# A change to a kernel

A Trainium2 kernel in Tile for eight cores. Each change is traced through the code before it is run; then its result is given, and at the end why.

## The inputs

From the reference program:

~~~python
kernel_name = 'mk_recurrent_d1_jaxref_r8_7c90e2'
~~~

The reference program's inputs, by name, type and shape, before any split over the cores:

~~~text
L0_attn_x: bfloat16 [4, 1024, 256]
L0_attn_q_w: bfloat16 [256, 256]
L0_attn_q_b: bfloat16 [256]
L0_attn_k_w: bfloat16 [256, 256]
L0_attn_k_b: bfloat16 [256]
L0_attn_v_w: bfloat16 [256, 256]
L0_attn_v_b: bfloat16 [256]
L0_attn_o_w: bfloat16 [256, 256]
L0_attn_o_b: bfloat16 [256]
L0_ffn_gate_w: bfloat16 [256, 8]
L0_ffn_fc1_w: bfloat16 [8, 256, 256]
L0_ffn_fc1_b: bfloat16 [8, 256]
L0_ffn_fc2_w: bfloat16 [8, 256, 256]
L0_ffn_fc2_b: bfloat16 [8, 256]
L0_ffn_alpha: bfloat16 [8]
~~~

## The kernel

This version passes the check below. Parts that the changes do not touch are left out, as marked.

~~~python
from contextlib import ExitStack
import concourse.bass as bass
from concourse import mybir
F32 = mybir.dt.float32
BF16 = mybir.dt.bfloat16
U32 = mybir.dt.uint32
ACTF = mybir.ActivationFunctionType
ALU = mybir.AluOpType
ENG = mybir.EngineType
AX = mybir.AxisListType
SHIFT = 25.0
HI = 75.0
LO = 68.0
EPS = 1e-5
def input_shard_spec():
    return {"L0_attn_x": (("core_a", "core_b"), None, None)}
def kernel(tc, ins, outs):
    nc = tc.nc
    out = outs[0]
    x = ins["L0_attn_x"]
    with ExitStack() as st:
        st.enter_context(nc.allow_low_precision(reason="bf16 operands, fp32 accumulation"))
        st.enter_context(nc.allow_non_contiguous_dma(reason="small bias loads"))
        sb = st.enter_context(tc.sbuf_pool(name="sb", bufs=1))
# ... lines 25 to 27 left out
        big = st.enter_context(tc.psum_pool(name="big", bufs=3))
        sm = st.enter_context(tc.psum_pool(name="sm", bufs=1))
        dram = st.enter_context(tc.tile_pool(name="dr", bufs=1, space=bass.MemoryType.DRAM))
# ... lines 31 to 33 left out
        xa = sb.tile([128, 8, 256], BF16, name="xa")
        wnat = {n: sb.tile([128, 2, 256], BF16, name=f"w{n}n") for n in "qkvo"}
        qraw = sb.tile([1, 4, 4, 16], BF16, name="qraw")
        kraw = sb.tile([1, 4, 4, 16], BF16, name="kraw")
        vcol = sb.tile([128, 2], BF16, name="vcol")
        obraw = sb.tile([1, 256], BF16, name="obraw")
        qA = sb.tile([128, 4, 4, 32], BF16, name="qA")
        kA = sb.tile([128, 4, 4, 32], BF16, name="kA")
        qR = sb.tile([128, 128], BF16, name="qR")
        kR = sb.tile([128, 128], BF16, name="kR")
        gwt = sb.tile([128, 2, 8], BF16, name="gwt")
        f1 = sb.tile([128, 8, 2, 256], BF16, name="f1")
        f2 = sb.tile([128, 8, 2, 256], BF16, name="f2")
        fb1 = sb.tile([128, 8, 2], BF16, name="fb1")
        alp = sb.tile([128, 8], BF16, name="alp")
# ... lines 49 to 61 left out
        epst = sb.tile([128, 1], F32, name="epst")
        nc.vector.memset(epst[:], EPS)
        dum = sb.tile([128, 1], F32, name="dum")
# ... lines 65 to 80 left out
        )
        def iota(ap, pat, base=0, cm=0):
            nc.gpsimd.iota(ap, pat, base=base, channel_multiplier=cm,
                           allow_small_or_imprecise_dtypes=True)
        pidx = sb.tile([128, 1], F32, name="pidx")
        idc = sb.tile([128, 128], F32, name="idc")
        jlo = sb.tile([128, 128], F32, name="jlo")
        irow = sb.tile([33, 128], F32, name="irow")
        thr = sb.tile([128, 1], F32, name="thr")
        par = sb.tile([128, 8], F32, name="par")
        hsrc = sb.tile([128, 2], F32, name="hsrc")
        wqT = sb.tile([128, 2, 16, 32], BF16, name="wqT")
        wkT = sb.tile([128, 2, 16, 32], BF16, name="wkT")
        VA = sb.tile([128, 8, 16, 32], BF16, name="VA")
        ones = sb.tile([128, 128], BF16, name="ones")
        cmb = sb.tile([128, 4, 32], BF16, name="cmb")
        cT = sb.tile([128, 4, 128], BF16, name="cT")
        fb2 = sb.tile([128, 256], BF16, name="fb2")
        obr = sb.tile([128, 256], BF16, name="obr")
        ident = sb.tile([128, 128], BF16, name="ident")
        hv = sb.tile([128, 1], F32, name="hv")
        perm = sb.tile([128, 128], BF16, name="perm")
        mA = sb.tile([128, 2, 128], BF16, name="mA")
        mB = sb.tile([128, 2, 64], BF16, name="mB")
        iota(pidx[:], [[0, 1]], cm=1)
        iota(idc[:], [[1, 128]])
        iota(jlo[:, 0:64], [[2, 64]])
# ... lines 108 to 111 left out
        warmt = sb.tile([128, 512], BF16, name="warmt")
# ... lines 113 to 131 left out
        for g in range(4):
            iota(thr[32 * g : 32 * g + 32, :], [[0, 1]], cm=4)
        iota(par[:], [[1, 8]])
        nc.gpsimd.memset(ones[:], 1.0)
        nc.gpsimd.memset(cmb[:], 0.0)
        nc.gpsimd.memset(cT[:], 0.0)
        nc.gpsimd.memset(fb2[:], 0.0)
        nc.gpsimd.memset(obr[:], 0.0)
        every = sb.tile([128, 4, 8, 256], BF16, name="every")
# ... lines 141 to 145 left out
        xo = sb.tile([128, 4, 256], BF16, name="xo")
# ... lines 147 to 175 left out
        def mask_consts():
            for b in range(2):
                thb = sb.tile([128, 1], F32, name=f"thb{b}")
                nc.vector.tensor_scalar(out=thb[:], in0=thr[:], scalar1=2.0 * b, scalar2=hv[:],
                                        op0=ALU.add, op1=ALU.add)
                nc.vector.tensor_scalar(out=mB[:, b, :], in0=jlo[:, 0:64], scalar1=thb[:],
                                        scalar2=None, op0=ALU.is_equal)
                nc.vector.tensor_scalar(out=mA[:, b, :], in0=jlo[:], scalar1=thb[:],
                                        scalar2=-1.0e30, op0=ALU.is_gt, op1=ALU.mult)
        sel = sb.tile([128, 2, 32], BF16, name="sel")
        inv = sb.tile([128, 4, 4, 2], F32, name="inv")
        lov = sb.tile([128, 4], F32, name="lov")
        mN = sb.tile([128, 2, 128], BF16, name="mN")
        mpad = sb.tile([128, 4, 4, 32], BF16, name="mpad")
        gm = sb.tile([128, 4, 4], F32, name="gm")
        mx0 = sb.tile([128, 2, 4, 4], F32, name="mx0")
        mx11 = sb.tile([128, 2, 4, 4], F32, name="mx11")
        gsqs = {}
        def guard_memsets():
            nc.gpsimd.memset(sel[:], 0.0)
            for g in range(4):
                nc.gpsimd.memset(sel[32 * g : 32 * g + 32, 0, g : g + 1], 1.0)
            nc.gpsimd.memset(inv[:], 0.0)
            for t in range(1, 4):
                for J in range(2 * t + 2):
                    if (t, J) != (1, 1):
                        lim = HI + SHIFT + max(0, 256 * t - 128 * J - 127)
                        nc.gpsimd.memset(inv[:, t, J // 2, J % 2 : J % 2 + 1], 1.0 / (lim * lim))
            nc.gpsimd.memset(lov[:, 0:1], 0.0)
            nc.gpsimd.memset(lov[:, 1:4], 1.0 / (LO - SHIFT))
            nc.gpsimd.memset(mpad[:], 0.0)
        def guard_consts():
            d1 = sb.tile([128, 2], F32, name="gd1")
            tok = sb.tile([128, 2], F32, name="tok")
            nc.vector.tensor_scalar(out=d1[:, 0:1], in0=thr[:], scalar1=4.0, scalar2=None,
                                    op0=ALU.is_ge)
            nc.vector.tensor_scalar(out=d1[:, 1:2], in0=thr[:], scalar1=64.0, scalar2=d1[:, 0:1],
                                    op0=ALU.is_le, op1=ALU.mult)
            nc.vector.tensor_scalar(out=sel[:, 0], in0=sel[:, 0], scalar1=d1[:, 1:2], scalar2=None,
                                    op0=ALU.mult)
            nc.vector.tensor_scalar(out=sel[:, 1], in0=sel[:, 0], scalar1=-1.0, scalar2=None,
                                    op0=ALU.mult)
            nc.vector.tensor_scalar(out=tok[:, 0:1], in0=pidx[:], scalar1=2.0, scalar2=hv[:],
                                    op0=ALU.mult, op1=ALU.add)
            nc.vector.tensor_scalar(out=tok[:, 1:2], in0=tok[:, 0:1], scalar1=-128.0, scalar2=None,
                                    op0=ALU.add)
            for b in range(2):
                nc.vector.tensor_scalar(out=mN[:, b, :], in0=jlo[:], scalar1=tok[:, b : b + 1],
                                        scalar2=-1.0e30, op0=ALU.is_gt, op1=ALU.mult)
        def guard_sq(t):
            gsq = gsqs[t] = sb.tile([128, 4, 512], BF16, name=f"gsq{t}")
            js = slice(2 * t, 2 * t + 2)
            q = QT[:, :, js, :].rearrange("p t j c -> p t (j c)")
            e = nc.gpsimd
            e.tensor_tensor(out=gsq[:, :, 0:256], in0=q, in1=q, op=ALU.mult)
            e.tensor_tensor(out=gsq[:, :, 256:384], in0=KT[t][:], in1=KT[t][:], op=ALU.mult)
            for j in range(2):
                e.tensor_tensor(
                    out=gsq[:, :, 384 + 64 * j : 448 + 64 * j], in0=QT[:, :, 2 * t + j, 0:64],
                    in1=KT[t][:, :, 64 * j : 64 * j + 64], op=ALU.mult)
        def guard_pe(t):
            gp = sm.tile([128, 4, 128], F32, name="oacc", tag="oacc")
            for s_, a, b in ((0, 0, 3), (1, 3, 4)):
                for T in range(4):
                    nc.tensor.matmul(
                        out=gp[32 * T : 32 * T + 32, a:b, :], lhsT=sel[:, s_, :],
                        rhs=gsqs[t][:, T, 128 * a : 128 * b], start=s_ == 0, stop=True,
                        tile_position=(0, 32 * T), skip_group_check=True)
            nc.vector.tensor_reduce(out=gm[:, t, :], in_=gp[:], axis=AX.X, op=ALU.max)
        def guard_flag():
            cs = sb.tile([128, 38], F32, name="cs")
            c4 = cs[:, 0:32].rearrange("p (t c j) -> p t c j", t=4, c=4)
            bc = [128, 4, 4, 2]
            nc.vector.tensor_tensor(
                out=c4, in0=gm[:, :, 2:3].unsqueeze(3).to_broadcast(bc),
                in1=gm[:, :, 0:2].unsqueeze(1).to_broadcast(bc), op=ALU.mult)
            nc.vector.tensor_tensor(out=c4, in0=c4, in1=inv[:], op=ALU.mult)
            nc.vector.tensor_tensor(out=cs[:, 32:36], in0=gm[:, :, 3], in1=lov[:], op=ALU.mult)
            nc.vector.tensor_reduce(out=cs[:, 36:37], in_=cs[:, 0:36], axis=AX.X, op=ALU.max)
            nc.vector.tensor_reduce(out=cs[:, 37:38], in_=mx11[:, 1], axis=AX.XY, op=ALU.max)
            nc.vector.tensor_scalar(out=cs[:, 37:38], in0=cs[:, 37:38], scalar1=HI + 128.0,
                                    scalar2=None, op0=ALU.is_gt)
            vio = sb.tile([128, 1], BF16, name="vio")
            nc.vector.tensor_scalar(out=vio[:], in0=cs[:, 36:37], scalar1=1.0,
                                    scalar2=cs[:, 37:38], op0=ALU.is_gt, op1=ALU.add)
            fp = sm.tile([1, 1], F32, name="oacc", tag="oacc")
            nc.tensor.matmul(out=fp[:], lhsT=vio[:], rhs=ones[:, 0:1], start=True, stop=True)
            f = sb.tile([1, 1], U32, name="flag")
            nc.vector.tensor_scalar(out=f[:], in0=fp[:], scalar1=1.0, scalar2=None, op0=ALU.min)
            return f
        def max_half(t, J, gp, mx):
            s_ = big.tile([128, 2, 512], F32, name="big", tag="big")
            for T in range(4):
                for g2 in range(2):
                    g = 2 * gp + g2
                    nc.tensor.matmul(
                        out=s_[:, g2, 128 * T : 128 * T + 128],
                        lhsT=KT[t][32 * g : 32 * g + 32, T, :],
                        rhs=QT[32 * g : 32 * g + 32, T, J, :], start=T == 0,
                        stop=T == 3 and J < 2 * t, tile_position=(32 * g, 0),
                        skip_group_check=True)
            if J >= 2 * t:
                for g2 in range(2):
                    nc.tensor.matmul(
                        out=s_[:, g2, :].rearrange("p (t c) -> p t c", t=4), lhsT=ident[:],
                        rhs=mN[:, J - 2 * t, :].unsqueeze(1).to_broadcast([128, 4, 128]),
                        start=False, stop=True, skip_group_check=True)
            nc.vector.tensor_reduce(
                out=mx[:, J, 2 * gp : 2 * gp + 2, :],
                in_=s_[:].rearrange("p g (t c) -> p g t c", t=4), axis=AX.X, op=ALU.max)
        def max_apply(t, mx, kp):
            m = mx[:, 0]
            if t:
                nc.vector.tensor_scalar(out=m, in0=m, scalar1=-256.0 * t, scalar2=None, op0=ALU.add)
            for J in range(1, 2 * t + 2):
                nc.vector.scalar_tensor_tensor(out=m, in0=mx[:, J], scalar=128.0 * J - 256.0 * t,
                                               in1=m, op0=ALU.add, op1=ALU.max)
            nc.vector.tensor_scalar(out=mpad[:, :, :, 18].rearrange("p t g -> p g t"), in0=m,
                                    scalar1=-1.0, scalar2=None, op0=ALU.mult)
            for T in range(4):
                nc.tensor.matmul(out=kp[:, T, :], lhsT=mpad[:, T].rearrange("p g d -> p (g d)"),
                                 rhs=ident[:], start=True, stop=True)
            nc.vector.tensor_tensor(out=KT[t][:], in0=KT[t][:], in1=kp, op=ALU.add)
        def true_max(t):
            nb = 2 * t + 2
            mx = sb.tile([128, nb, 4, 4], F32, name=f"mx{t}")
            for g in range(4):
                for T in range(4):
                    for J in range(0, nb, 4):
                        n = min(4, nb - J)
                        s_ = sm.tile([128, n, 128], F32, name="oacc", tag="oacc")
                        nc.tensor.matmul(
                            out=s_[:], lhsT=KT[t][32 * g : 32 * g + 32, T, :],
                            rhs=QT[32 * g : 32 * g + 32, T, J : J + n, :], start=True, stop=True,
                            tile_position=(32 * g, 0))
                        if J + n == nb:
                            nc.vector.tensor_tensor(out=s_[:, n - 2 : n, :], in0=s_[:, n - 2 : n, :],
                                                    in1=mN[:], op=ALU.add)
                        nc.vector.tensor_reduce(out=mx[:, J : J + n, g, T], in_=s_[:], axis=AX.X,
                                                op=ALU.max)
            kp = sm.tile([128, 4, 128], F32, name="oacc", tag="oacc")
            max_apply(t, mx, kp[:])
        def if_flag(f):
            rv = nc.values_load(f[0:1, 0:1], engines=[ENG.PE, ENG.DVE], min_val=0, max_val=1)
            with tc.If(rv == 1):
                for t in (1, 2, 3):
                    true_max(t)
        CQ = sb.tile([128, 4, 128], F32, name="CQ")
        CK = sb.tile([128, 4, 128], F32, name="CK")
        def cq_ck():
            for A, r, C, tag in ((qA, qR, CQ, "mm"), (kA, kR, CK, "oacc")):
                cp = sm.tile([128, 4, 128], F32, name=tag, tag=tag)
# ... lines 328 to 331 left out
        wvT = sb.tile([128, 2, 256], BF16, name="wvT")
        woT = sb.tile([128, 2, 256], BF16, name="woT")
        def wtrans(n):
            tag = "mm" if n in "qo" else "oacc"
            ps = sm.tile([128, 2, 256], BF16, name=tag, tag=tag)
            for oc in range(2):
                for kc in range(2):
                    nc.tensor.transpose(
                        out=ps[:, kc, oc * 128 : (oc + 1) * 128],
                        in_=wnat[n][:, oc, kc * 128 : (kc + 1) * 128],
                        identity=ident[:],
                    )
            return ps
        def wev(n, ps):
            if n in "qk":
                nc.scalar.activation(
                    out=(wqT if n == "q" else wkT)[:, :, :, 1:17],
                    in_=ps[:].rearrange("p c (h d) -> p c h d", d=16),
                    func=ACTF.Copy, scale=1.0 if n == "q" else 0.25,
                )
            else:
                nc.scalar.activation(out=(wvT if n == "v" else woT)[:], in_=ps[:], func=ACTF.Copy)
        def fold_bias():
            bp = sm.tile([1, 256], F32, name="mm", tag="mm")
            for kc in range(2):
                nc.tensor.matmul(out=bp[:], lhsT=vcol[:, kc : kc + 1], rhs=woT[:, kc, :],
                                 start=kc == 0, stop=kc == 1)
            nc.vector.tensor_tensor(out=obr[0:1, :], in0=bp[:], in1=obraw[:], op=ALU.add)
        xn = sb.tile([128, 8, 256], BF16, name="xn")
        xnT = sb.tile([128, 2, 8, 128], BF16, name="xnT")
        QT = sb.tile([128, 4, 8, 128], BF16, name="QT")
        KT = [sb.tile([128, 4, 128], BF16, name=f"KT{t}") for t in range(4)]
        lnb = {}
        mvs = sb.tile([128, 8, 2], F32, name="mvs")
        def ln_stats(t):
            st6 = lnp.tile([128, 2, 6], F32, name="st6")
            mv = mvs[:, 2 * t : 2 * t + 2, :]
            rs = lnp.tile([128, 2], F32, name="rs")
# ... lines 370 to 383 left out
        def trans(t):
            ps = big.tile([128, 2, 2, 128], F32, name="big", tag="big")
            for kc in range(2):
                for i in range(2):
                    nc.tensor.matmul(
                        out=ps[:, kc, i, :], lhsT=xn[:, 2 * t + i, kc * 128 : (kc + 1) * 128],
                        rhs=perm[:], start=True, stop=True,
                    )
            nc.scalar.activation(out=xnT[:, :, 2 * t : 2 * t + 2, :], in_=ps[:], func=ACTF.Copy)
        qps = {}
        kvs = {}
        def q_mm(t):
            qp = qps[t] = big.tile([128, 4, 256], F32, name="big", tag="big")
            for T in range(4):
                for kc in range(2):
                    nc.tensor.matmul(
                        out=qp[:, T, :], lhsT=wqT[:, kc, 4 * T : 4 * T + 4, :],
                        rhs=xnT[:, kc, 2 * t : 2 * t + 2, :], start=kc == 0, stop=kc == 1,
                    )
        def q_ev(t):
            nc.vector.tensor_tensor(
                out=QT[:, :, 2 * t : 2 * t + 2, :],
                in0=qps[t][:].rearrange("p t (j c) -> p t j c", j=2),
                in1=CQ[:].unsqueeze(2).to_broadcast([128, 4, 2, 128]), op=ALU.add)
        def kv_mm(t):
            kv = kvs[t] = big.tile([128, 2, 512], F32, name="big", tag="big")
            kp = kv[:, 0].rearrange("p (t c) -> p t c", t=4)
            for T in range(4):
                for kc in range(2):
                    nc.tensor.matmul(
                        out=kp[:, T, :], lhsT=wkT[:, kc, 4 * T : 4 * T + 4, :],
                        rhs=xnT[:, kc, 2 * t : 2 * t + 2, 0:64], start=kc == 0, stop=kc == 1,
                    )
            vp = kv[:, 1].rearrange("p (j c) -> p j c", j=2)
            for i in range(2):
                for kc in range(2):
                    nc.tensor.matmul(
                        out=vp[:, i, :], lhsT=xnT[:, kc, 2 * t + i, :], rhs=wvT[:, kc, :],
                        start=kc == 0, stop=kc == 1,
                    )
        def k_ev(t):
            nc.vector.tensor_tensor(
                out=KT[t][:], in0=kvs[t][:, 0].rearrange("p (t c) -> p t c", t=4),
                in1=CK[:], op=ALU.add)
        def v_ev(t):
            nc.scalar.activation(
                out=VA[:, 2 * t : 2 * t + 2, :, 1:17],
                in_=kvs[t][:, 1].rearrange("p (j h d) -> p j h d", j=2, d=16), func=ACTF.Copy)
        def warm(n):
            wp = big.tile([128, 2, 512], F32, name="big", tag="big")
            for i in range(n):
                nc.tensor.matmul(out=wp[:, 0, :], lhsT=warmt[:, 0:128], rhs=warmt[:],
                                 start=True, stop=True)
        xoT = sb.tile([128, 2, 512], BF16, name="xoT")
        G = sb.tile([128, 8, 512], BF16, name="G")
        fb1f = sb.tile([128, 8, 2], F32, name="fb1f")
        def router_pe():
            ps = big.tile([128, 2, 512], F32, name="big", tag="big")
            for kc in range(2):
                for J in range(8):
                    nc.tensor.matmul(
                        out=ps[:, kc, 64 * J : 64 * J + 64],
                        lhsT=xa[:, J, kc * 128 : (kc + 1) * 128], rhs=perm[:, 0:64],
                        start=True, stop=True)
            nc.scalar.activation(out=xoT[:], in_=ps[:], func=ACTF.Copy)
        def router_lg():
            lgp = sm.tile([128, 5, 8], F32, name="mm", tag="mm")
# ... lines 451 to 458 left out
        def gelu_table():
            nc.scalar.activation(out=dum[:], in_=epst[:], func=ACTF.Gelu)
        def fb1c():
            nc.vector.tensor_copy(out=fb1f[:], in_=fb1[:])
        def router_stats():
            mh = sb.tile([128, 2, 8, 2], BF16, name="mh")
            nc.vector.tensor_copy(out=mh[:, 0], in_=mvs[:])
            nc.vector.tensor_tensor(out=mh[:, 1], in0=mvs[:], in1=mh[:, 0], op=ALU.subtract)
            sp = sm.tile([128, 4, 2], F32, name="oacc", tag="oacc")
            mhv = mh[:].rearrange("p s (t b) f -> p s b t f", b=2)
            for s_ in range(2):
                for b in range(2):
                    nc.tensor.matmul(
                        out=sp[64 * b : 64 * b + 64], lhsT=perm[:, 0:64], rhs=mhv[:, s_, b],
                        start=s_ == 0, stop=s_ == 1, tile_position=(0, 64 * b),
                        skip_group_check=True)
            mv2 = sb.tile([128, 4, 2], F32, name="mv2")
            rs2 = sb.tile([128, 4], F32, name="rs2")
            nc.vector.tensor_copy(out=mv2[:], in_=sp[:])
            nc.scalar.activation(out=rs2[:], in_=mv2[:, :, 1], func=ACTF.Sqrt, bias=epst[:])
            return mv2, rs2
        def router_dve(lgp, rst):
            mv2, rs2 = rst
            gs = sb.tile([128, 8], F32, name="gs")
            nc.vector.tensor_copy(out=gs[:], in_=lgp[:, 4, :])
            lg = sb.tile([128, 4, 8], F32, name="lg")
            nmg = sb.tile([128, 4, 8], F32, name="nmg")
            bc = [128, 4, 8]
            nc.vector.reciprocal(out=rs2[:], in_=rs2[:])
            nc.vector.tensor_tensor(out=nmg[:], in0=gs[:].unsqueeze(1).to_broadcast(bc),
                                    in1=mv2[:, :, 0:1].to_broadcast(bc), op=ALU.mult)
            nc.vector.tensor_tensor(out=lg[:], in0=lgp[:, 0:4, :], in1=nmg[:], op=ALU.subtract)
            return lg, rs2, bc
        def router_dve1(r):
            lg, rs2, bc = r
            nc.vector.tensor_tensor(out=lg[:], in0=lg[:],
                                    in1=rs2[:].unsqueeze(2).to_broadcast(bc), op=ALU.mult)
            mx = sb.tile([128, 4, 8], F32, name="mx")
            mi = sb.tile([128, 4, 8], U32, name="mi")
            for t in range(4):
                nc.vector.max(out=mx[:, t, :], in_=lg[:, t, :])
            for t in range(4):
                nc.vector.max_index(out=mi[:, t, :], in_max=mx[:, t, :], in_values=lg[:, t, :])
            mif = sb.tile([128, 4, 2], F32, name="mif")
            nc.vector.tensor_copy(out=mif[:], in_=mi[:, :, 0:2])
            dl = sb.tile([128, 4], F32, name="dl")
            ex = sb.tile([128, 4], F32, name="ex")
            w12 = sb.tile([128, 4, 2], F32, name="w12")
            nc.vector.tensor_tensor(out=dl[:], in0=mx[:, :, 1], in1=mx[:, :, 0], op=ALU.subtract)
            oh = sb.tile([128, 4, 2, 8], F32, name="oh")
            bc4 = [128, 4, 2, 8]
            nc.vector.tensor_tensor(
                out=oh[:], in0=par[:].unsqueeze(1).unsqueeze(1).to_broadcast(bc4),
                in1=mif[:].unsqueeze(3).to_broadcast(bc4), op=ALU.is_equal)
            return lg, oh, dl, ex, w12, bc, bc4
        def router_exp(r):
            nc.scalar.activation(out=r[3][:], in_=r[2][:], func=ACTF.Tanh, scale=0.5)
        def router_dve2(r):
            lg, oh, dl, ex, w12, bc, bc4 = r
            for k in range(2):
                nc.vector.tensor_scalar(out=w12[:, :, k], in0=ex[:], scalar1=k - 0.5, scalar2=0.5,
                                        op0=ALU.mult, op1=ALU.add)
            nc.vector.tensor_tensor(out=oh[:], in0=oh[:],
                                    in1=w12[:].unsqueeze(3).to_broadcast(bc4), op=ALU.mult)
            nc.vector.tensor_tensor(out=lg[:], in0=oh[:, :, 0, :], in1=oh[:, :, 1, :], op=ALU.add)
            nc.vector.tensor_tensor(out=cmb[:, :, 0:8], in0=lg[:],
                                    in1=alp[:].unsqueeze(1).to_broadcast(bc), op=ALU.mult)
        def router_out():
            cps = sm.tile([32, 4, 128], BF16, name="mm", tag="mm")
            for t in range(4):
                nc.tensor.transpose(out=cps[:, t, :], in_=cmb[:, t, :], identity=ident[:])
            nc.vector.tensor_copy(out=cT[0:32], in_=cps[:])
            cd = dram.tile([8, 512], BF16, name="cd")
            nc.sync.dma_start(out=cd[:], in_=cT[0:8].rearrange("p t c -> p (t c)"))
            for e in range(0, 8, 4):
                nc.sync.dma_start(out=G[:, e : e + 4], in_=cd[e : e + 4, :].partition_broadcast(128))
        hT = sb.tile([128, 8, 2, 512], BF16, name="hT")
        def ffn1(e):
            hp = big.tile([128, 2, 512], F32, name="big", tag="big")
            for ic in range(2):
                for kc in range(2):
                    nc.tensor.matmul(
                        out=hp[:, ic, :], lhsT=f1[:, e, kc, ic * 128 : (ic + 1) * 128],
                        rhs=xnT[:, kc, :, 0:64], start=kc == 0, stop=kc == 1,
                    )
            for ic in range(2):
                nc.scalar.activation(out=hT[:, e, ic, :], in_=hp[:, ic, :], func=ACTF.Gelu,
                                     bias=fb1f[:, e, ic : ic + 1])
        def hmul(e):
            (nc.gpsimd if e >= 6 else nc.vector).tensor_tensor(
                out=hT[:, e], in0=hT[:, e], in1=G[:, e].unsqueeze(1).to_broadcast([128, 2, 512]),
                op=ALU.mult)
        gt = sb.tile([128, 4, 256], F32, name="gt")
        def ffn2(a):
            box = {}
            def first(i):
                if i == 0:
                    box["fp"] = sm.tile([128, 2, 256], F32, name="mm", tag="mm")
                nc.tensor.matmul(out=box["fp"][:, i, :], lhsT=cT[:, 2 * a + i, :], rhs=fb2[:],
                                 start=i == 0, stop=False, skip_group_check=True)
            def mid(i, e, ic):
                c = 128 * (2 * a + i)
                nc.tensor.matmul(
                    out=box["fp"][:, i, :], lhsT=hT[:, e, ic, c : c + 128], rhs=f2[:, e, ic, :],
                    start=False, stop=e == 7 and ic == 1, skip_group_check=True)
            def last():
                th = wk.tile([128, 2, 256], F32, name="th")
                nc.scalar.activation(out=th[:], in_=box["fp"][:], func=ACTF.Tanh, scale=0.5)
                nc.vector.scalar_tensor_tensor(out=gt[:, 2 * a : 2 * a + 2, :], in0=th[:],
                                               scalar=1.0, in1=box["fp"][:], op0=ALU.add,
                                               op1=ALU.mult)
            l = [lambda i=i: first(i) for i in range(2)]
            for e in range(8):
                for ic in range(2):
                    for i in range(2):
                        l.append(lambda i=i, e=e, ic=ic: mid(i, e, ic))
            l.append(last)
            return l
# ... lines 577 to 579 left out
        def qk_exp(t, J):
# ... lines 581 to 584 left out
            P = pb.tile([128, 4, 4, 128], BF16, name="P")
            Ps[t, J] = P
            for gp in range(2):
                s = big.tile([128, 2, 512], F32, name="big", tag="big")
# ... lines 589 to 598 left out
                if J >= 2 * t:
                    for b in range(2):
                        for g2 in range(2):
                            g = 2 * gp + g2
                            nc.tensor.matmul(
                                out=s[:, g2, 0 : 4 * w].rearrange(
                                    "p (t c) -> p t c", t=4)[:, :, 0:64],
                                lhsT=mA[32 * g : 32 * g + 32, b, :],
                                rhs=mB[32 * g : 32 * g + 32, b, :].unsqueeze(1).to_broadcast(
                                    [32, 4, 64]),
                                start=False, stop=b == 1,
                                tile_position=(32 * g, 0), skip_group_check=True,
                            )
# ... lines 612 to 615 left out
        def pv(t, J):
            if J == 0:
                oaccs[t] = sm.tile([128, 4, 128], F32, name="oacc", tag="oacc")
            P = Ps.pop((t, J))
            lo = 64 if J == 2 * t + 1 else 0
            for T in range(4):
                for g in range(4):
                    nc.tensor.matmul(
                        out=oaccs[t][32 * g : 32 * g + 32, T, lo:128],
                        lhsT=VA[:, J, 4 * T + g, :], rhs=P[:, g, T, lo:128],
                        start=J == 0 and T == 0, stop=J == 2 * t + 1,
                        tile_position=(0, 32 * g), skip_group_check=True)
        def ev_o(t):
            os_ = wk.tile([128, 4, 128], BF16, name="os")
            nc.vector.tensor_copy(out=os_[:], in_=oaccs[t][:])
            return os_
        def norm(os_, tag):
            tp = sm.tile([128, 4, 4, 32], BF16, name=tag, tag=tag)
# ... lines 634 to 636 left out
            rc = wk.tile([128, 4, 4, 1], F32, name="rc")
            nc.vector.reciprocal(out=rc[:], in_=tp[:, :, :, 0:1])
            at = wk.tile([128, 16, 16], BF16, name="at")
# ... lines 640 to 643 left out
        def trans_o(t, at, tag):
            aps = sm.tile([128, 2, 128], BF16, name=tag, tag=tag)
# ... lines 646 to 649 left out
            aTs[t] = sb.tile([128, 2, 128], BF16, name=f"aT{t}")
            nc.vector.tensor_copy(out=aTs[t][:], in_=aps[:])
        def final(t, n, k):
            sp = sm.tile([128, n, 256], F32, name="mm", tag="mm")
            for i in range(n):
                nc.tensor.matmul(out=sp[:, i, :], lhsT=ones[:], rhs=obr[:], start=i == 0,
                                 stop=False, skip_group_check=True)
                for kc in range(2):
                    nc.tensor.matmul(out=sp[:, i, :], lhsT=aTs[t + i][:, kc, :], rhs=woT[:, kc, :],
                                     start=False, stop=kc == 1, skip_group_check=True)
            ts = slice(t, t + n)
            v = wk.tile([128, n, 256], F32, name="v")
            nc.vector.scalar_tensor_tensor(out=v[:], in0=gt[:, ts, :], scalar=0.5, in1=sp[:],
                                           op0=ALU.mult, op1=ALU.mult)
            ot = sb.tile([128, n, 256], BF16, name=f"ot{t}")
            nc.vector.tensor_tensor(out=ot[:], in0=v[:], in1=xo[:, ts, :], op=ALU.add)
            ev = every[:, ts] if n == 1 else every[:, ts].rearrange("p t r d -> p r t d")
            src = ot[:, 0, :] if n == 1 else ot[:]
            inc = 0
            for i in range(n):
                inc += cc.remote_dma_broadcast_einops(
                    every[:, t + i], ot[:, i, :], remote_sem=cc.sems[k],
                    repeat="R p f -> S p R f")
            cc.wait_inc(cc.sems[k], inc, acquire=[every[:, ts]])
            orr = out[:, :, :].rearrange("b (t p h) d -> t p b (h d)", t=4, p=128, h=2)
            for i in range(n):
                nc.sync.dma_start(
                    out=orr[t + i], in_=every[:, t + i].rearrange("p (b h) d -> p b (h d)", h=2))
# ... lines 678 to 713 left out
        guard_sq(1)
        router_pe()
        rst = router_stats()
        trans(3)
        v_ev(1)
# ... lines 719 to 725 left out
        router_exp(rr)
        kv_mm(2)
        k_ev(2)
        v_ev(2)
        guard_sq(2)
        router_dve2(rr)
        ffn1(1)
        router_out()
        q_mm(3)
        q_ev(3)
        guard_consts()
        ffn1(2)
        kv_mm(3)
        k_ev(3)
        v_ev(3)
        guard_sq(3)
        max_half(1, 1, 0, mx11)
        ffn1(3)
        guard_pe(0)
        max_half(1, 1, 1, mx11)
        po = wtrans("o")
        wev("o", po)
        ffn1(4)
        guard_pe(1)
        fold_bias()
        ffn1(5)
        guard_pe(2)
        ffn1(6)
        hmul(6)
        guard_pe(3)
        ffn1(7)
        fA = guard_flag()
        hmul(7)
        for e in range(2):
            hmul(e)
        fa, fb = ffn2(1), ffn2(0)
        def fill(l, n):
            for _ in range(min(n, len(l))):
                l.pop(0)()
        fill(fa, 8)
        if_flag(fA)
        for e in range(2, 6):
            hmul(e)
        units = [(t, J) for t in (2, 3, 1, 0) for J in range(2 * t + 2)]
        pieces = [(0, J, gp, mx0) for J in range(2) for gp in range(2)]
        nfill = {0: 5, 1: 7, 2: 7, 3: 7, 4: 9, 6: 8, 7: 9, 8: 9, 9: 9}
        pend = []
        done = {}
        todo = []
        for k, (t, J) in enumerate(units):
            qk_exp(t, J)
            pend.append((t, J))
            fill(fa if k < 5 else fb, nfill.get(k, 0))
            if k >= 11 and todo:
# ... lines 780 to 786 left out
                    def n_(tt=tt):
                        done[tt] = norm(done[tt], "mm")
# ... lines 789 to 793 left out
            if 10 <= k < 14:
                max_half(*pieces.pop(0))
            if k == 15:
                kp = big.tile([128, 4, 128], F32, name="big", tag="big")
# ... lines 798 to 802 left out
        at = norm(os_, "oacc")
# ... lines 804 to 806 left out
~~~

## The check

Each version is built for the chip and then run in the instruction-level simulator with its race detector on. The run must end, and the outputs must be finite and agree with the reference within bounds. A version can fail by a data race, a semaphore race, a deadlock, NaN or inf, wrong values, a read of memory that it has not written, or a refusal by the build. The simulator fills memory that was never written with NaN and refuses most reads of bytes that still belong to an earlier tile. Tile gives a tile its slot at its first write; tiles of one tag take their slots in the order in which the code first writes them, while other ready work may be reordered; a deadlock over slots is found when the kernel is built.

## Change 1, to the kernel above

~~~diff
--- before.py
+++ after.py
@@ -100,8 +100,9 @@
         ident = sb.tile([128, 128], BF16, name="ident")
         hv = sb.tile([128, 1], F32, name="hv")
         perm = sb.tile([128, 128], BF16, name="perm")
-        mA = sb.tile([128, 2, 128], BF16, name="mA")
-        mB = sb.tile([128, 2, 64], BF16, name="mB")
+        mA = sb.tile([128, 128], BF16, name="mA")
+        eye = sb.tile([128, 2, 128], BF16, name="eye")
+        r64 = sb.tile([128, 2], F32, name="r64")
         iota(pidx[:], [[0, 1]], cm=1)
         iota(idc[:], [[1, 128]])
         iota(jlo[:, 0:64], [[2, 64]])
@@ -131,6 +132,8 @@
         nc.gpsimd.memset(VA[:, :, :, 17:32], 0.0)
         for g in range(4):
             iota(thr[32 * g : 32 * g + 32, :], [[0, 1]], cm=4)
+        for g in range(2):
+            iota(r64[64 * g : 64 * g + 64, :], [[64, 2]], cm=1)
         iota(par[:], [[1, 8]])
         nc.gpsimd.memset(ones[:], 1.0)
         nc.gpsimd.memset(cmb[:], 0.0)
@@ -175,38 +178,37 @@
                                     scalar2=None, op0=ALU.mult)
         def mask_consts():
             for b in range(2):
-                thb = sb.tile([128, 1], F32, name=f"thb{b}")
-                nc.vector.tensor_scalar(out=thb[:], in0=thr[:], scalar1=2.0 * b, scalar2=hv[:],
-                                        op0=ALU.add, op1=ALU.add)
-                nc.vector.tensor_scalar(out=mB[:, b, :], in0=jlo[:, 0:64], scalar1=thb[:],
+                nc.vector.tensor_scalar(out=eye[:, b, :], in0=idc[:], scalar1=r64[:, b : b + 1],
                                         scalar2=None, op0=ALU.is_equal)
-                nc.vector.tensor_scalar(out=mA[:, b, :], in0=jlo[:], scalar1=thb[:],
-                                        scalar2=-1.0e30, op0=ALU.is_gt, op1=ALU.mult)
+            th2 = sb.tile([128, 1], F32, name="th2")
+            nc.vector.tensor_scalar(out=th2[:], in0=r64[:, 0:1], scalar1=2.0, scalar2=hv[:],
+                                    op0=ALU.mult, op1=ALU.add)
+            nc.vector.tensor_scalar(out=mA[:], in0=jlo[:], scalar1=th2[:], scalar2=-1.0e30,
+                                    op0=ALU.is_gt, op1=ALU.mult)
         sel = sb.tile([128, 2, 32], BF16, name="sel")
-        inv = sb.tile([128, 4, 4, 2], F32, name="inv")
-        lov = sb.tile([128, 4], F32, name="lov")
+        inv = sb.tile([128, 4, 2, 8], F32, name="inv")
+        lov = sb.tile([128, 4, 2], F32, name="lov")
         mN = sb.tile([128, 2, 128], BF16, name="mN")
         mpad = sb.tile([128, 4, 4, 32], BF16, name="mpad")
-        gm = sb.tile([128, 4, 4], F32, name="gm")
+        gm = sb.tile([128, 4, 8], F32, name="gm")
         mx0 = sb.tile([128, 2, 4, 4], F32, name="mx0")
-        mx11 = sb.tile([128, 2, 4, 4], F32, name="mx11")
+        mx11 = sb.tile([128, 2], F32, name="mx11")
         gsqs = {}
         def guard_memsets():
             nc.gpsimd.memset(sel[:], 0.0)
             for g in range(4):
                 nc.gpsimd.memset(sel[32 * g : 32 * g + 32, 0, g : g + 1], 1.0)
             nc.gpsimd.memset(inv[:], 0.0)
-            for t in range(1, 4):
-                for J in range(2 * t + 2):
-                    if (t, J) != (1, 1):
-                        lim = HI + SHIFT + max(0, 256 * t - 128 * J - 127)
-                        nc.gpsimd.memset(inv[:, t, J // 2, J % 2 : J % 2 + 1], 1.0 / (lim * lim))
-            nc.gpsimd.memset(lov[:, 0:1], 0.0)
+            for i in range(2, 8):
+                for J in range(i + 1):
+                    if (i, J) != (2, 1):
+                        lim = HI + SHIFT + max(0, 128 * (i - J) - 127)
+                        nc.gpsimd.memset(inv[:, i // 2, i % 2, J : J + 1], 1.0 / (lim * lim))
+            nc.gpsimd.memset(lov[:, 0], 0.0)
             nc.gpsimd.memset(lov[:, 1:4], 1.0 / (LO - SHIFT))
             nc.gpsimd.memset(mpad[:], 0.0)
         def guard_consts():
             d1 = sb.tile([128, 2], F32, name="gd1")
-            tok = sb.tile([128, 2], F32, name="tok")
             nc.vector.tensor_scalar(out=d1[:, 0:1], in0=thr[:], scalar1=4.0, scalar2=None,
                                     op0=ALU.is_ge)
             nc.vector.tensor_scalar(out=d1[:, 1:2], in0=thr[:], scalar1=64.0, scalar2=d1[:, 0:1],
@@ -215,49 +217,49 @@
                                     op0=ALU.mult)
             nc.vector.tensor_scalar(out=sel[:, 1], in0=sel[:, 0], scalar1=-1.0, scalar2=None,
                                     op0=ALU.mult)
-            nc.vector.tensor_scalar(out=tok[:, 0:1], in0=pidx[:], scalar1=2.0, scalar2=hv[:],
-                                    op0=ALU.mult, op1=ALU.add)
-            nc.vector.tensor_scalar(out=tok[:, 1:2], in0=tok[:, 0:1], scalar1=-128.0, scalar2=None,
-                                    op0=ALU.add)
-            for b in range(2):
-                nc.vector.tensor_scalar(out=mN[:, b, :], in0=jlo[:], scalar1=tok[:, b : b + 1],
-                                        scalar2=-1.0e30, op0=ALU.is_gt, op1=ALU.mult)
         def guard_sq(t):
             gsq = gsqs[t] = sb.tile([128, 4, 512], BF16, name=f"gsq{t}")
             js = slice(2 * t, 2 * t + 2)
             q = QT[:, :, js, :].rearrange("p t j c -> p t (j c)")
-            e = nc.gpsimd
-            e.tensor_tensor(out=gsq[:, :, 0:256], in0=q, in1=q, op=ALU.mult)
+            nc.gpsimd.tensor_tensor(out=gsq[:, :, 0:256], in0=q, in1=q, op=ALU.mult)
+            e = nc.vector if t == 3 else nc.gpsimd
             e.tensor_tensor(out=gsq[:, :, 256:384], in0=KT[t][:], in1=KT[t][:], op=ALU.mult)
             for j in range(2):
                 e.tensor_tensor(
                     out=gsq[:, :, 384 + 64 * j : 448 + 64 * j], in0=QT[:, :, 2 * t + j, 0:64],
                     in1=KT[t][:, :, 64 * j : 64 * j + 64], op=ALU.mult)
         def guard_pe(t):
-            gp = sm.tile([128, 4, 128], F32, name="oacc", tag="oacc")
+            tag = "mm" if t % 2 else "oacc"
+            gp = sm.tile([128, 4, 128], F32, name=tag, tag=tag)
             for s_, a, b in ((0, 0, 3), (1, 3, 4)):
                 for T in range(4):
                     nc.tensor.matmul(
                         out=gp[32 * T : 32 * T + 32, a:b, :], lhsT=sel[:, s_, :],
                         rhs=gsqs[t][:, T, 128 * a : 128 * b], start=s_ == 0, stop=True,
                         tile_position=(0, 32 * T), skip_group_check=True)
-            nc.vector.tensor_reduce(out=gm[:, t, :], in_=gp[:], axis=AX.X, op=ALU.max)
+            nc.vector.tensor_reduce(out=gm[:, t, :], in_=gp[:].rearrange("p a (b c) -> p (a b) c", b=2), axis=AX.X,
+                                    op=ALU.max)
         def guard_flag():
-            cs = sb.tile([128, 38], F32, name="cs")
-            c4 = cs[:, 0:32].rearrange("p (t c j) -> p t c j", t=4, c=4)
-            bc = [128, 4, 4, 2]
+            cs = sb.tile([128, 74], F32, name="cs")
+            q2 = sb.tile([128, 4, 2], F32, name="q2")
+            c4 = cs[:, 0:64].rearrange("p (t b j) -> p t b j", t=4, b=2)
+            bc = [128, 4, 2, 8]
+            nc.vector.tensor_reduce(out=q2[:], in_=gm[:, :, 0:4].rearrange("p t (j b) -> p t j b", b=2),
+                                    axis=AX.X, op=ALU.max)
+            nc.vector.tensor_tensor(out=cs[:, 64:72].rearrange("p (t b) -> p t b", b=2),
+                                    in0=gm[:, :, 6:8], in1=lov[:], op=ALU.mult)
             nc.vector.tensor_tensor(
-                out=c4, in0=gm[:, :, 2:3].unsqueeze(3).to_broadcast(bc),
-                in1=gm[:, :, 0:2].unsqueeze(1).to_broadcast(bc), op=ALU.mult)
+                out=c4, in0=gm[:, :, 4:6].unsqueeze(3).to_broadcast(bc),
+                in1=q2[:].rearrange("p t j -> p (t j)").unsqueeze(1).unsqueeze(1).to_broadcast(bc),
+                op=ALU.mult)
+            nc.vector.tensor_tensor(out=cs[:, 73:74], in0=mx11[:, 0:1], in1=mx11[:, 1:2], op=ALU.max)
             nc.vector.tensor_tensor(out=c4, in0=c4, in1=inv[:], op=ALU.mult)
-            nc.vector.tensor_tensor(out=cs[:, 32:36], in0=gm[:, :, 3], in1=lov[:], op=ALU.mult)
-            nc.vector.tensor_reduce(out=cs[:, 36:37], in_=cs[:, 0:36], axis=AX.X, op=ALU.max)
-            nc.vector.tensor_reduce(out=cs[:, 37:38], in_=mx11[:, 1], axis=AX.XY, op=ALU.max)
-            nc.vector.tensor_scalar(out=cs[:, 37:38], in0=cs[:, 37:38], scalar1=HI + 128.0,
+            nc.vector.tensor_scalar(out=cs[:, 73:74], in0=cs[:, 73:74], scalar1=HI + 128.0,
                                     scalar2=None, op0=ALU.is_gt)
+            nc.vector.tensor_reduce(out=cs[:, 72:73], in_=cs[:, 0:72], axis=AX.X, op=ALU.max)
             vio = sb.tile([128, 1], BF16, name="vio")
-            nc.vector.tensor_scalar(out=vio[:], in0=cs[:, 36:37], scalar1=1.0,
-                                    scalar2=cs[:, 37:38], op0=ALU.is_gt, op1=ALU.add)
+            nc.vector.tensor_scalar(out=vio[:], in0=cs[:, 72:73], scalar1=1.0,
+                                    scalar2=cs[:, 73:74], op0=ALU.is_gt, op1=ALU.add)
             fp = sm.tile([1, 1], F32, name="oacc", tag="oacc")
             nc.tensor.matmul(out=fp[:], lhsT=vio[:], rhs=ones[:, 0:1], start=True, stop=True)
             f = sb.tile([1, 1], U32, name="flag")
@@ -276,20 +278,36 @@
                         skip_group_check=True)
             if J >= 2 * t:
                 for g2 in range(2):
-                    nc.tensor.matmul(
-                        out=s_[:, g2, :].rearrange("p (t c) -> p t c", t=4), lhsT=ident[:],
-                        rhs=mN[:, J - 2 * t, :].unsqueeze(1).to_broadcast([128, 4, 128]),
-                        start=False, stop=True, skip_group_check=True)
+                    r = slice(64 * g2, 64 * g2 + 64)
+                    nc.tensor.matmul(
+                        out=s_[:, g2, :].rearrange("p (t c) -> p t c", t=4),
+                        lhsT=eye[r, J - 2 * t, :],
+                        rhs=mA[r, :].unsqueeze(1).to_broadcast([64, 4, 128]),
+                        start=False, stop=True, tile_position=(64 * g2, 0), skip_group_check=True)
             nc.vector.tensor_reduce(
                 out=mx[:, J, 2 * gp : 2 * gp + 2, :],
                 in_=s_[:].rearrange("p g (t c) -> p g t c", t=4), axis=AX.X, op=ALU.max)
+        def pair_max(gp):
+            s_ = big.tile([128, 2, 512], F32, name="big", tag="big")
+            for T in range(4):
+                for g2 in range(2):
+                    g = 2 * gp + g2
+                    nc.tensor.matmul(
+                        out=s_[:, g2, 64 * T : 64 * T + 64],
+                        lhsT=QT[32 * g : 32 * g + 32, T, 1, :],
+                        rhs=KT[1][32 * g : 32 * g + 32, T, 0:64], start=T == 0, stop=T == 3,
+                        tile_position=(32 * g, 0), skip_group_check=True)
+            nc.vector.tensor_reduce(out=mx11[:, gp : gp + 1], in_=s_[:, :, 0:256], axis=AX.XY,
+                                    op=ALU.max)
         def max_apply(t, mx, kp):
             m = mx[:, 0]
             if t:
                 nc.vector.tensor_scalar(out=m, in0=m, scalar1=-256.0 * t, scalar2=None, op0=ALU.add)
             for J in range(1, 2 * t + 2):
-                nc.vector.scalar_tensor_tensor(out=m, in0=mx[:, J], scalar=128.0 * J - 256.0 * t,
-                                               in1=m, op0=ALU.add, op1=ALU.max)
+                r = slice(64 if J == 2 * t + 1 else 0, 128)
+                nc.vector.scalar_tensor_tensor(
+                    out=mx[r, 0], in0=mx[r, J], scalar=128.0 * J - 256.0 * t, in1=mx[r, 0],
+                    op0=ALU.add, op1=ALU.max)
             nc.vector.tensor_scalar(out=mpad[:, :, :, 18].rearrange("p t g -> p g t"), in0=m,
                                     scalar1=-1.0, scalar2=None, op0=ALU.mult)
             for T in range(4):
@@ -318,6 +336,14 @@
         def if_flag(f):
             rv = nc.values_load(f[0:1, 0:1], engines=[ENG.PE, ENG.DVE], min_val=0, max_val=1)
             with tc.If(rv == 1):
+                tok = sb.tile([128, 2], F32, name="tok")
+                nc.vector.tensor_scalar(out=tok[:, 0:1], in0=pidx[:], scalar1=2.0, scalar2=hv[:],
+                                        op0=ALU.mult, op1=ALU.add)
+                nc.vector.tensor_scalar(out=tok[:, 1:2], in0=tok[:, 0:1], scalar1=-128.0, scalar2=None,
+                                        op0=ALU.add)
+                for b in range(2):
+                    nc.vector.tensor_scalar(out=mN[:, b, :], in0=jlo[:], scalar1=tok[:, b : b + 1],
+                                            scalar2=-1.0e30, op0=ALU.is_gt, op1=ALU.mult)
                 for t in (1, 2, 3):
                     true_max(t)
         CQ = sb.tile([128, 4, 128], F32, name="CQ")
@@ -406,15 +432,16 @@
                 in0=qps[t][:].rearrange("p t (j c) -> p t j c", j=2),
                 in1=CQ[:].unsqueeze(2).to_broadcast([128, 4, 2, 128]), op=ALU.add)
         def kv_mm(t):
-            kv = kvs[t] = big.tile([128, 2, 512], F32, name="big", tag="big")
-            kp = kv[:, 0].rearrange("p (t c) -> p t c", t=4)
+            kt = big.tile([128, 4, 128], F32, name="big", tag="big")
+            vt = sm.tile([128, 2, 256], F32, name="oacc", tag="oacc")
+            kvs[t] = (kt, vt)
+            kp, vp = kt[:], vt[:]
             for T in range(4):
                 for kc in range(2):
                     nc.tensor.matmul(
                         out=kp[:, T, :], lhsT=wkT[:, kc, 4 * T : 4 * T + 4, :],
                         rhs=xnT[:, kc, 2 * t : 2 * t + 2, 0:64], start=kc == 0, stop=kc == 1,
                     )
-            vp = kv[:, 1].rearrange("p (j c) -> p j c", j=2)
             for i in range(2):
                 for kc in range(2):
                     nc.tensor.matmul(
@@ -423,12 +450,12 @@
                     )
         def k_ev(t):
             nc.vector.tensor_tensor(
-                out=KT[t][:], in0=kvs[t][:, 0].rearrange("p (t c) -> p t c", t=4),
+                out=KT[t][:], in0=kvs[t][0][:],
                 in1=CK[:], op=ALU.add)
         def v_ev(t):
             nc.scalar.activation(
                 out=VA[:, 2 * t : 2 * t + 2, :, 1:17],
-                in_=kvs[t][:, 1].rearrange("p (j h d) -> p j h d", j=2, d=16), func=ACTF.Copy)
+                in_=kvs[t][1][:].rearrange("p j (h d) -> p j h d", d=16), func=ACTF.Copy)
         def warm(n):
             wp = big.tile([128, 2, 512], F32, name="big", tag="big")
             for i in range(n):
@@ -545,10 +572,11 @@
                 nc.scalar.activation(out=hT[:, e, ic, :], in_=hp[:, ic, :], func=ACTF.Gelu,
                                      bias=fb1f[:, e, ic : ic + 1])
         def hmul(e):
-            (nc.gpsimd if e >= 6 else nc.vector).tensor_tensor(
+            (nc.gpsimd if e < 3 else nc.vector).tensor_tensor(
                 out=hT[:, e], in0=hT[:, e], in1=G[:, e].unsqueeze(1).to_broadcast([128, 2, 512]),
                 op=ALU.mult)
         gt = sb.tile([128, 4, 256], F32, name="gt")
+        HE = [3, 4, 5, 0, 6, 7, 1, 2]
         def ffn2(a):
             box = {}
             def first(i):
@@ -560,7 +588,7 @@
                 c = 128 * (2 * a + i)
                 nc.tensor.matmul(
                     out=box["fp"][:, i, :], lhsT=hT[:, e, ic, c : c + 128], rhs=f2[:, e, ic, :],
-                    start=False, stop=e == 7 and ic == 1, skip_group_check=True)
+                    start=False, stop=e == HE[-1] and ic == 1, skip_group_check=True)
             def last():
                 th = wk.tile([128, 2, 256], F32, name="th")
                 nc.scalar.activation(out=th[:], in_=box["fp"][:], func=ACTF.Tanh, scale=0.5)
@@ -568,7 +596,7 @@
                                                scalar=1.0, in1=box["fp"][:], op0=ALU.add,
                                                op1=ALU.mult)
             l = [lambda i=i: first(i) for i in range(2)]
-            for e in range(8):
+            for e in HE:
                 for ic in range(2):
                     for i in range(2):
                         l.append(lambda i=i, e=e, ic=ic: mid(i, e, ic))
@@ -597,18 +625,15 @@
                             tile_position=(32 * g, 0), skip_group_check=True,
                         )
                 if J >= 2 * t:
-                    for b in range(2):
-                        for g2 in range(2):
-                            g = 2 * gp + g2
-                            nc.tensor.matmul(
-                                out=s[:, g2, 0 : 4 * w].rearrange(
-                                    "p (t c) -> p t c", t=4)[:, :, 0:64],
-                                lhsT=mA[32 * g : 32 * g + 32, b, :],
-                                rhs=mB[32 * g : 32 * g + 32, b, :].unsqueeze(1).to_broadcast(
-                                    [32, 4, 64]),
-                                start=False, stop=b == 1,
-                                tile_position=(32 * g, 0), skip_group_check=True,
-                            )
+                    for g2 in range(2):
+                        r = slice(64 * g2, 64 * g2 + 64)
+                        nc.tensor.matmul(
+                            out=s[:, g2, 0 : 4 * w].rearrange(
+                                "p (t c) -> p t c", t=4)[:, :, 0:64],
+                            lhsT=mA[r, :],
+                            rhs=eye[r, 0, 0:64].unsqueeze(1).to_broadcast([64, 4, 64]),
+                            start=False, stop=True, tile_position=(64 * g2, 0),
+                            skip_group_check=True)
                 nc.scalar.activation(
                     out=P[:, 2 * gp : 2 * gp + 2, :, lo:128],
                     in_=s[:, :, 0 : 4 * w].rearrange("p g (t c) -> p g t c", t=4),
@@ -714,6 +739,7 @@
         guard_sq(1)
         router_pe()
         rst = router_stats()
+        guard_consts()
         trans(3)
         v_ev(1)
         gelu_table()
@@ -723,60 +749,55 @@
         ffn1(0)
         rr = router_dve(lgp, rst)
         rr = router_dve1(rr)
+        kv_mm(2)
+        v_ev(2)
         router_exp(rr)
-        kv_mm(2)
         k_ev(2)
-        v_ev(2)
         guard_sq(2)
+        ffn1(1)
+        q_mm(3)
         router_dve2(rr)
-        ffn1(1)
+        q_ev(3)
         router_out()
-        q_mm(3)
-        q_ev(3)
-        guard_consts()
         ffn1(2)
         kv_mm(3)
         k_ev(3)
         v_ev(3)
         guard_sq(3)
-        max_half(1, 1, 0, mx11)
+        pair_max(0)
         ffn1(3)
         guard_pe(0)
-        max_half(1, 1, 1, mx11)
+        pair_max(1)
         po = wtrans("o")
         wev("o", po)
+        guard_pe(1)
         ffn1(4)
-        guard_pe(1)
-        fold_bias()
+        guard_pe(2)
         ffn1(5)
-        guard_pe(2)
+        guard_pe(3)
+        hmul(0)
         ffn1(6)
-        hmul(6)
-        guard_pe(3)
+        fA = guard_flag()
         ffn1(7)
-        fA = guard_flag()
-        hmul(7)
-        for e in range(2):
+        for e in range(1, 8):
             hmul(e)
         fa, fb = ffn2(1), ffn2(0)
         def fill(l, n):
             for _ in range(min(n, len(l))):
                 l.pop(0)()
-        fill(fa, 8)
         if_flag(fA)
-        for e in range(2, 6):
-            hmul(e)
+        fold_bias()
         units = [(t, J) for t in (2, 3, 1, 0) for J in range(2 * t + 2)]
         pieces = [(0, J, gp, mx0) for J in range(2) for gp in range(2)]
-        nfill = {0: 5, 1: 7, 2: 7, 3: 7, 4: 9, 6: 8, 7: 9, 8: 9, 9: 9}
+        nfill = {k: 6 for k in range(1, 13)}
         pend = []
         done = {}
         todo = []
         for k, (t, J) in enumerate(units):
             qk_exp(t, J)
             pend.append((t, J))
-            fill(fa if k < 5 else fb, nfill.get(k, 0))
-            if k >= 11 and todo:
+            fill(fa or fb, nfill.get(k, 0))
+            if k >= 13 and todo:
                 todo.pop(0)()
             while len(pend) > 1:
                 u = pend.pop(0)
@@ -791,9 +812,9 @@
                         todo.append(lambda: final(2, 2, 0))
                     if tt == 1:
                         todo.append(lambda: final(1, 1, 1))
-            if 10 <= k < 14:
+            if 12 <= k < 16:
                 max_half(*pieces.pop(0))
-            if k == 15:
+            if k == 16:
                 kp = big.tile([128, 4, 128], F32, name="big", tag="big")
                 max_apply(0, mx0, kp[:])
         pv(*pend.pop(0))
~~~

### Trace

1. The hunks, in order.
 - Constants: `mA` shrinks to [128,128], `mB` goes, `eye` and `r64` are new.
 - `mask_consts` is rewritten.
 - Guard: `inv`, `lov`, `gm`, `mx11` get new shapes. The `mN` computation moves into the `If`. `guard_sq(3)` goes partly to VectorE. `guard_pe` alternates tags `mm`/`oacc`. `guard_flag` is rebuilt on 74 columns.
 - `max_half` masks with 64-row matmuls. `pair_max` is new. `max_apply` uses a partition slice.
 - `kv_mm` splits into `kt` (`big`) and `vt` (`oacc`).
 - `hmul` changes engines, and `HE` reorders the experts.
 - `qk_exp` gets one 64-row mask matmul per bank.
 - Schedule: `guard_consts`, `kv_mm(2)`, `fold_bias`, fills and pops move.

2. Are the new mask values right? `iota(r64[64 * g : 64 * g + 64, :], [[64, 2]], cm=1)` gives r64[p,b] = p%64 + 64b, so `eye[p,b,c]` is 1 where c = p%64 + 64b. `th2` = 2(p%64) + hv. The old `thb` was 4(p%32) + 2b + hv, matched against `jlo[:,0:64]`; it names own token 2c+hv with c = 2(p%32)+b. The new product over 64 rows is mA[c, key] for own column c: the same mask with one matmul. Both halves of the partitions hold the same rows, so `r` at 0 or 64 serves. Products with 0 are -1e30·0 = 0, so no NaN arises.

3. `max_half`, J=0: `eye[r,0]` puts the mask on output rows 0–63, and rows 64–127 (the later block) stay unmasked, which is right. J=1: rows 64–127 are masked; rows 0–63 hold future keys without a mask. `max_apply` answers with `r = slice(64 if J == 2 * t + 1 else 0, 128)`, so rows 0–63 never take that column. Both inputs start at partition 64, hence the same quadrant. In `true_max` the last J is skipped the same way, where `mN` would have given -1e30.

4. Can the mask matmul collide with a score matmul in its bank? Bank g2 receives scores from row tile 32g, g = 2gp+g2, then a mask from rows 64·g2. For gp=0, g2=1: rows 32–63, then 64–127. Between them the g2=0 mask needs rows 0–63, which overlaps. For gp=1, g2=0: scores on rows 64–95 into bank 0, then a mask on rows 0–63 into bank 0, with only the g=3 matmul between. These row groups are disjoint. The Trainium skill's PSUM page says different row tiles may not access one bank at once, and reports the measured error for row tiles of one tiling mode. Here the modes differ (32-row, then 64-row), and the skill does not say whether a change of mode overlaps. TensorE matmuls start and complete in program order, by its TensorE page, so the accumulation order holds; bank overlap is not excluded by any line. This remains the open risk.

5. `gm` and the flag: `guard_pe` reduces [128,4,128] as eight groups of 64. Groups 0–3 are q² for J=2t and 2t+1 in halves, 4–5 are k² for i=2t, 2t+1, and 6–7 are the diagonal products. `q2` takes the maximum over each pair, giving J=2t+j; flattened it is 8 long, matching `inv[t, b, J]` with i=2t+b. First trip i=2: J=0 gives 100+129, J=1 is left to `pair_max`, J=2 gives 100. Last i=7, J=7: 100. Pair (3,1) has lim 229 in `inv`. `pair_max` takes key block 1 against `KT[1]` columns 0–63, exactly i=2. It writes columns 0:256 of each bank and reads `s_[:, :, 0:256]`, so nothing unwritten is read. `cs` columns 0:64, 64:72, 72 and 73 are all written before `vio`.

6. Does `vt` in the single `oacc` slot deadlock? The hard place is kv 1: `router_stats` writes `sp` (`oacc`) before the code reaches `v_ev(1)`. `sp` waits for `vt`'s release, which needs `v_ev(1)`. That activation needs only the V matmuls and `VA`; nothing in it needs `sp`, and Tile may take ready work ahead. No cycle. kv 2: `v_ev(2)` follows `kv_mm(2)`. kv 3: `v_ev(3)` precedes `guard_pe(0)`. The calls for t=0 and the start of t=1 lie in left-out lines.

7. Tag `mm`: `lgp`, then `cps`, `po`, `guard_pe(1)`, `guard_pe(3)`, `fold_bias`, and the `fp` of `fa`. Each reader is coded before the next writer. `oacc`: `guard_pe(0)`, `guard_pe(2)`, the flag's `fp`, `true_max`, and `oaccs`. The same holds. PSUM stays 3·2 + 2 = 8 banks.

8. Fills: each list has 2+32+1 = 35 items. k=1..5 takes 30 of `fa`, k=6 the last 5; k=7..11 takes 30 of `fb`, k=12 the last 5. `todo` pops begin at k=13, so no `norm` in `mm` comes between a box's first and last. `HE` ends with expert 2, and `e == HE[-1]` sets its stop. `pieces` pop at k=12..15, `max_apply(0)` runs at k=16, and the t=0 units begin at k=18.

9. `fold_bias` after `if_flag` writes `obr` row 0; `final` reads it from a `todo` at k≥13 or later, so the bias is there. `mN` is now written only inside the `If`, and its only remaining reader, `true_max`, is inside too, on the same branch. `tok` reads `pidx`, `jlo`, `hv` on VectorE, one of the branch's engines.

10. `guard_consts` earlier: it needs `thr` and the memsets of `sel`. The call of `guard_memsets` is in left-out lines, and only three lines separate `gelu_table()` from `ffn1(0)`; its place is not decided here. Engines are legal: GpSimd `hmul` touches SBUF only, and the VectorE products of `guard_sq(3)` use SBUF tiles. SBUF grows little: `eye` adds 512 bytes while `mA` and `mB` give back as much.

11. Weighed: the layouts, slots and schedule close. The riskiest new access is the 64-row mask write into bank 0 behind a 32-row score write for gp=1, possible as a bank conflict but shown by the skill only within one tiling mode; queue order covers its accumulation. The forecast is a pass, with that conflict as the leading alternative.

Verdict before the run: it passes the check (chance of passing: 61 in 100).

### Result

The version deadlocked.

~~~text
concourse.bass_interp.DeadlockException: Deadlock detected!
Tile oacc_495 (needed by I-496, InstMatmult from kernel.py::498) is waiting for a slot of tag 'oacc' (without tag= or offset=, a tile's tag is its name) of pool 'sm' (bufs=1); all of that tag's slots are held by oacc_455.
If the tiles on a line above must be live at the same time, raise bufs= for their tag or give some of them another tag.
Core 0, ins I-497, InstMatmult from kernel.py::498 deadlocked waiting for instruction I-496, InstMatmult from kernel.py::498 to start in instruction I-497
Core 0, ins I-498, InstMatmult from kernel.py::498 deadlocked waiting for instruction I-497, InstMatmult from kernel.py::498 to start in instruction I-498
Core 0, ins I-502, InstTensorCopy from kernel.py::504 deadlocked waiting for instruction I-499, InstMatmult from kernel.py::498 to complete in instruction I-502
Core 0, ins I-502, InstTensorCopy from kernel.py::504 deadlocked waiting for instruction I-498, InstMatmult from kernel.py::498 to complete in instruction I-502
Core 0, ins I-503, InstActivation from kernel.py::505 deadlocked waiting for instruction I-502, InstTensorCopy from kernel.py::504 to complete in instruction I-503
Core 0, ins I-505, InstTensorScalarPtr from kernel.py::212 deadlocked waiting for instruction I-502, InstTensorCopy from kernel.py::504 to start in instruction I-505
Core 0, ins I-506, InstTensorScalarPtr from kernel.py::214 deadlocked waiting for instruction I-505, InstTensorScalarPtr fr
~~~

## Trying a fix

Step 6 of the trace cleared this pair and was wrong. The message says that oacc_495, first written by I-496 at line 498, needs the one slot of tag oacc, held by oacc_455. Line 498 is the matmul of router_stats into sp. The holder is very likely vt of kv_mm(1), whose call is left out: its only reader, v_ev(1), is called after router_stats(). So sp waits for v_ev(1), while I-502 (line 504, the copy of sp) waits for the matmuls, and I-503 (line 505, the Sqrt on ScalarE) waits for I-502, ahead of v_ev(1) on the same engine. The split of kv_mm, with vt in oacc, closed this ring. The repair puts the reader before the next oacc writer. Moving v_ev(1) before router_stats() keeps the split. The calls for 2 and 3 already have that order. The message is cut at I-506.

~~~diff
--- before.py
+++ after.py
@@ -739,8 +739,8 @@
         guard_sq(1)
         router_pe()
+        v_ev(1)
         rst = router_stats()
         guard_consts()
         trans(3)
-        v_ev(1)
         gelu_table()
         q_mm(2)
~~~

The ScalarE copy of vt now stands before the Sqrt, so the slot can free without waiting for sp. No tile, count or byte of space is added. What may have been hidden is a second fault: sel read by the earlier guard_consts() if its memsets come later in left-out lines, or the 64-row mask matmuls in the banks of 32-row scores. The other printed oacc and mm tiles have their readers before the next writer, so a pass is likelier. Chance of passing: 77 in 100.

The patched version passed the check.

The run confirms the order on ScalarE as the fault, and the pass shows that neither second fault named in the forecast stops the check; the patched version was not run on a chip. The patch cures the fault and keeps the split of `kv_mm`. It gives up only the late place of the V copy. A place directly before `router_pe()` would also put the reader ahead of `sp`. That `vt` of `kv_mm(1)` holds the slot rested on a left-out call; the pass, with only its reader moved, bears it out.

## Why change 1 failed

A tile's slot is free only after its last reader, and on an engine that `tc.manual_schedule` orders, as here, a reader behind a blocked instruction of its own engine cannot run. Readiness of its data does not help: the reordering of ready work did not bring `v_ev(1)` forward here. Before change 1, V lay in the second half of the `kv` tile in `big`, with three slots, so `sp` in `oacc` did not wait for the late `v_ev(1)`.

On a chip. The build stops while the instructions are being ordered, so no program exists and nothing reaches a chip.

The trace in hindsight. Step 6 went wrong. It picked out the right pair, `sp` and `vt`, and then closed it with "nothing in it needs `sp`, and Tile may take ready work ahead". Data need was checked; place in the ScalarE queue was not. Writing down the ScalarE sequence of the printed calls would have shown the `Sqrt` into `rs2`, the copy in `trans(3)`, then `v_ev(1)`, with the first blocked by the slot that the last must free.

Step 7 begins its `oacc` list at `guard_pe(0)`, after the `vt` tiles of kv 2 and kv 3. Step 6 had judged those rightly: their `v_ev` calls precede the next `oacc` writer. In step 11's "the layouts, slots and schedule close", the part on slots and schedule rests on step 6 and falls with it; the part on layouts does not.

Step 9 has a slip without effect on the result: `tok` reads `pidx` and `hv`, and it is the computation of `mN` that reads `jlo`.

The possible bank conflict of step 4 stands unchanged in the patched version. The simulator accepted it there; the check does not run it on a chip.

To carry over. When a change moves a tile to a tag with one slot, list its last reader and the next writer of that tag. Then check that the reader does not wait for the new tile by any path, such as through its data, or by standing, on its own engine or on one that it waits for, behind an instruction that needs the new tile directly or through others.
